# A change to a kernel

A Trainium2 kernel in raw Bass. Each change is traced through the code before it is run; then its result is given, and at the end why.

## The inputs

The reference program's inputs, by name, type and shape:

~~~text
L0_attn_x: float32 [4, 256, 256]
L0_attn_Wq: float32 [128, 256]
L0_attn_Wk: float32 [128, 256]
L0_attn_Wv: float32 [256, 256]
L0_attn_Wog: float32 [256, 256]
L0_attn_Wig: float32 [8, 256]
L0_attn_big: float32 [8]
L0_attn_Wfg: float32 [8, 256]
L0_attn_bfg: float32 [8]
L0_attn_gamma: float32 [8, 32]
L0_attn_Wout: float32 [256, 256]
L0_ffn_router_w: float32 [16, 256]
L0_ffn_expert_bias: float32 [16]
L0_ffn_gate_proj: float32 [16, 256, 224]
L0_ffn_up_proj: float32 [16, 256, 224]
L0_ffn_down_proj: float32 [16, 224, 256]
L1_attn_Wq: float32 [128, 256]
L1_attn_Wk: float32 [128, 256]
L1_attn_Wkg1: float32 [16, 256]
L1_attn_Wkg2: float32 [128, 16]
L1_attn_bkg2: float32 [128]
L1_attn_Wv: float32 [256, 256]
L1_attn_Wg: float32 [256, 256]
L1_attn_bg: float32 [256]
L1_attn_Wo: float32 [256, 256]
L1_ffn_gate_weight: float32 [32, 256]
L1_ffn_gate_up_proj: float32 [32, 192, 256]
L1_ffn_down_proj: float32 [32, 256, 96]
L1_ffn_layer_alpha: float32 []
~~~

## The kernel

This version passes the check below. Parts that the changes do not touch are left out, as marked.

~~~python
import itertools
from contextlib import ExitStack
import concourse.bass as bass
from concourse import mybir
ALU = mybir.AluOpType
ACT = mybir.ActivationFunctionType
F32 = mybir.dt.float32
F32R = mybir.dt.float32r
BF16 = mybir.dt.bfloat16
U32 = mybir.dt.uint32
I32 = mybir.dt.int32
AX_X = mybir.AxisListType.X
P = 128
BANK = 512
def build_kernel(nc, a, out):
    B, S, D = a["x"].shape
    T = B * S
    NT = T // P
    KD = D // P
    TB = S // P
    HALF = NT // 2
    NH0 = 8
    DV0 = D // NH0
    DQ0 = P // NH0
    CAP = 15.0
    EPS_M = 1e-6
    NH1 = 16
    DV1 = D // NH1
    DK1 = P // NH1
    GATE_NORM = 16.0
    KSCALE = 128.0 ** -0.5
    EPS_G = 1e-5
    EPS_LN = 1e-5
    TAU = 0.05
    E0, I0 = a["gateup0"].shape[0], a["gateup0"].shape[2] // 2
    PAIR, QUAD = 2, 4
    E1, I1 = a["gateup1"].shape[0] * QUAD, a["gateup1"].shape[2] // 2 // QUAD
    V0, O0, Q0, K0, IG0, FG0 = 0, D, 2 * D, 2 * D + P, 2 * D + 2 * P, 2 * D + 2 * P + 32
    W0C = FG0 + 32
    V1, G1, Q1, K1, Z1 = 0, D, 2 * D, 2 * D + P, 2 * D + 2 * P
    W1C = Z1 + P
    with ExitStack() as ctx:
        def sb(name, shape, dt=F32):
            return ctx.enter_context(nc.sbuf_tensor(name, shape, dt))
        def sem(name):
            return ctx.enter_context(nc.semaphore(name))
        PS = ctx.enter_context(nc.psum_tensor("PS", [P, 8, BANK], F32))
        def bank(n):
            return PS[:, n, :]
        TOP0 = 4
        SLOT_TILES = (T * TOP0 - E0) // P + E0
        TABLE = 48
        xg = nc.dram_tensor("xg", (E0 * T, D), F32).ap()
        yg = nc.dram_tensor("yg", (SLOT_TILES * P, D), F32).ap()
        ident = sb("ident", [P, P])
        identb = sb("identb", [P, P], BF16)
        futb = sb("futb", [P, P], BF16)
        zb = sb("zb", [P, BANK], BF16)
        head_masks = sb("head_masks", [P, 4])
        gate_b = sb("gate_b", [P, 2])
        gate_bs = sb("gate_bs", [P, 2])
        gamma = sb("gamma", [P, KD])
        bias_r0 = sb("bias_r0", [P, E0])
        alpha = sb("alpha", [P, 1])
        bkg = sb("bkg", [P, 1])
        bg = sb("bg", [1, D])
        wkg2 = sb("wkg2", [16, P])
        iota_e = sb("iota_e", [P, E1])
        first8 = sb("first8", [P, 8])
        sums = sb("sums", [P, E0 + E1 + NH1])
        wr_sum = sums[:, 0:E0 + E1]
        head_sum = sums[:, E0 + E1:E0 + E1 + NH1]
        block2 = sb("block2", [P, 2, 2 * NH1])
        sel0 = sb("sel0", [P, B * NH0], F32R)
        rep1 = sb("rep1", [P, 8, P], F32R)
        earlier = sb("earlier", [P, P], BF16)
# ... lines 77 to 84 stand in the diff
        XL = sb("XL", [P, KD, T], F32R)
        HTH, HTL = XH, XL
        OGATE = sb("OGATE", [P, NT, D])
        HC = sb("HC", [P, NT, D])
        QT = sb("QT", [P, T])
        LT = QT[0:2 * (E0 + E1), :]
        VXC = NT * NH0 * (DV0 + 1)
        FA_WORDS = KD * T + KD * W0C + VXC + DV0 + 2 * T + KD * D + 2 * BANK
        SQ = sb("SQ", [P, 4, D])
        FA = sb("FA", [P, FA_WORDS])
        at = 0
        def take(n):
            nonlocal at
            at += n
            return FA[:, at - n:at]
        XT = take(KD * T).rearrange("p (k t) -> p k t", k=KD)
        W0T = take(KD * W0C).rearrange("p (k n) -> p k n", k=KD)
        VXF = take(VXC + DV0)
        VX = VXF[:, 0:VXC].rearrange("p (t h v) -> p t h v", t=NT, h=NH0)
        KTE = take(T)
        KTO = take(T)
        AOT = take(2 * BANK).rearrange("p (n c) -> p n c", n=2)
        WO0T = take(KD * D).rearrange("p (k n) -> p k n", k=KD)
        at = 0
        DEC = take(T)
        KT = take(T)
        STATE = take(2 * T).rearrange("p (s t) -> p s t", s=2)
        QS = take(2 * T).rearrange("p (s t) -> p s t", s=2)
        OT = take(KD * T).rearrange("p (k t) -> p k t", k=KD)
        GLA_WORDS = at
        packed_at = FA[:, 0:NT * E0 * TOP0].rearrange("p (t e k) -> p t e k", t=NT, e=E0)
        packed_sum = FA[:, 512:512 + NT * TOP0]
        packed_off = FA[:, 576:576 + E0]
        passed = FA[0:1, 1024:1024 + TABLE * E0].rearrange("p (i e) -> p i e", i=TABLE)
# ... lines 119 to 127 stand in the diff
        MD = 2 * D
        SLOT = 2 * MG + 2 * MD
        EW3 = sb("EW3", [P, 2 * SLOT + max(2 * KD * W0C, 2 * KD * T)], F32R)
        RA = EW3[:, 2 * SLOT:]
        W3 = EW3[:, 0:3 * SLOT].rearrange("p (s c) -> p s c", s=3)
        W0H = RA[:, 0:KD * W0C].rearrange("p (k n) -> p k n", k=KD)
        W0L = RA[:, KD * W0C:2 * KD * W0C].rearrange("p (k n) -> p k n", k=KD)
        VTH = RA[:, 0:KD * T].rearrange("p (k t) -> p k t", k=KD)
        VTL = RA[:, KD * T:2 * KD * T].rearrange("p (k t) -> p k t", k=KD)
        DR = D + E0
        WO0H = sb("WO0H", [P, KD, DR], F32R)
        WO0L = sb("WO0L", [P, KD, DR], F32R)
        W1T = XB[:, :, :].rearrange("p t d -> p (t d)")[:, 0:KD * W1C].rearrange("p (k n) -> p k n", k=KD)
        W1H = sb("W1H", [P, KD, W1C], F32R)
        W1L = sb("W1L", [P, KD, W1C], F32R)
        WO1T = HC[:, 0:KD, :]
        WO1H = sb("WO1H", [P, KD, D], F32R)
        WO1L = sb("WO1L", [P, KD, D], F32R)
        WRT = sb("WRT", [P, KD, E0 + E1])
        WRC = E0 + E1
        WRS = sb("WRS", [P, KD, 2 * WRC], F32R)
        GI = sb("GI", [P, S])
        GF = sb("GF", [P, S])
        slots_f = GI[:, 0:NT * TOP0]
        ranked = GF[:, 0:HALF * E0 * TOP0].rearrange("p (t e k) -> p t e k", t=HALF, e=E0)
        etiles, elast, efirst = [GI[:, NT * TOP0 + n * E0:NT * TOP0 + (n + 1) * E0] for n in range(3)]
        NL = sb("NL", [P, S])
        AS = sb("AS", [P, S])
        MX = sb("MX", [P, S])
        rolled = NL[:, 0:P]
# ... lines 158 to 178 left out
        EQ = sb("EQ", [P, NT, E1])
# ... lines 180 to 183 left out
        slots, packed = [tix[:].rearrange("p t k -> p (t k)")[:, c:c + NT * TOP0] for c in (0, NT * TOP0)]
# ... lines 185 to 191 left out
        round_mark = sb("round_mark", [P, 3])
# ... lines 193 to 224 left out
        packed_ready = sem("packed_ready")
# ... lines 226 to 274 left out
        sil_done = sem("sil_done")
        h_ready = sem("h_ready")
        ht_done = sem("ht_done")
        hhi_done = sem("hhi_done")
        hlo_done = sem("hlo_done")
        dn_done = sem("dn_done")
        g_mm = sem("g_mm")
        g_read = sem("g_read")
        kg_abs = sem("kg_abs")
        kg_ln = sem("kg_ln")
        kg_log_sigmoid = sem("kg_log_sigmoid")
        dec_ready = sem("dec_ready")
        z_ready = sem("z_ready")
        vt_mm = sem("vt_mm")
        vt_hi = sem("vt_hi")
        vt_lo = sem("vt_lo")
        og_mm = sem("og_mm")
        og_silu = sem("og_silu")
        vr_mm = sem("vr_mm")
        d1_done = sem("d1_done")
        s_done = sem("s_done")
        qs_done = sem("qs_done")
        qs_last = sem("qs_last")
        o_mm = sem("o_mm")
        qs_used = sem("qs_used")
        zero_set = sem("zero_set")
        xg_zero = sem("xg_zero")
        mask_ready = sem("mask_ready")
        rank_mm = sem("rank_mm")
        slots_ready = sem("slots_ready")
        tables_ready = sem("tables_ready")
# ... lines 306 to 312 stand in the diff
        sx_lo = sem("sx_lo")
        sgu_done = sem("sgu_done")
        ssil_done = sem("ssil_done")
        sh_ready = sem("sh_ready")
        sht_done = sem("sht_done")
        shh_done = sem("shh_done")
        shl_done = sem("shl_done")
# ... lines 320 to 325 stand in the diff
            def link(self, ins):
                ins.then_inc(self.s, 1)
                self.n += 1
                self.eng.wait_ge(self.s, self.n)
            def mark(self, ins):
                ins.then_inc(self.s, 1)
                self.n += 1
                return self.n
            def need(self, n):
                self.eng.wait_ge(self.s, n)
        def y_bank(t):
            return bank((2, 3, 4, 5, 6, 7, 0, 1)[t])
        def col(ap, n):
            return ap.unsqueeze(2).broadcast_to([P, ap.shape[1], n])
        def wait_past(eng, s, count):
            if not isinstance(count, int) or count > 0:
                eng.wait_ge(s, count)
        def wait_x(eng, n, t):
            before = (n - 1) * (NT // 2)
            if t // 2 % 2:
                eng.wait_ge(x_act, NT + before + 2 * (t // 4) + t % 2 + 1)
            else:
                eng.wait_ge(x_dve, before + 2 * (t // 4) + t % 2 + 1)
        class Moe:
            def __init__(self, n, E, I, pair, parts, chunks, top):
                self.n, self.E, self.I, self.pair, self.parts = n, E // (pair * parts), I * pair, pair, parts
                self.group = pair * parts
                self.top = top
                self.units = NT
                self.total = self.E * self.units
                self.body = 2 * self.units
# ... lines 357 to 366 left out
            def buffers(self, par):
# ... lines 368 to 374 left out
                else:
                    g = [FA[:, 0:n], RA[:, 0:n], RA[:, n:2 * n]]
                    d = [FA[:, GLA_WORDS:GLA_WORDS + self.dcols], RA[:, 2 * n:2 * n + self.dcols],
# ... lines 378 to 420 left out
        def _(sp):
            sp.dma_start(XT, a["xT"].rearrange("(k p) t -> p k t", p=P)).then_inc(ld_xt, 16)
            sp.dma_start(W0T, a["w0T"].rearrange("(k p) n -> p k n", p=P)).then_inc(ld_w0, 16)
            consts = [(ident[:], a["ident"]), (identb[:], a["identb"]), (futb[:], a["futb"]),
                      (head_masks[:], a["head_masks"]), (gate_b[:], a["gate_b"]), (gamma[:], a["gamma"]),
                      (bias_r0[:], a["bias_r0"]), (alpha[:], a["alpha"]), (bkg[:], a["bkg"]), (bg[:], a["bg"]),
# ... lines 427 to 435 left out
            def load_expert(m, e, par, free_at):
# ... lines 437 to 440 left out
                sp.dma_start(land_g.rearrange("p (k c) -> p k c", k=KD),
                             gate_up[bass.ds(e, 1)].rearrange("o (k p) i -> p (o k) i", p=P)
                             ).then_inc(ld_exp[par], 16)
                sp.dma_start(land_d.rearrange("p (c d) -> p c d", d=D),
                             src[bass.ds(e, 1)].rearrange("o (c p) d -> p (o c) d", p=m.IP)
# ... lines 446 to 459 left out
        def _(pool):
# ... lines 461 to 471 left out
            ch.link(pool.memset(round_mark[:], 0.0))
# ... lines 473 to 483 left out
            def split_expert(m, par, loaded, free_at, ordinal):
# ... lines 485 to 487 left out
                pool.tensor_tensor(round_mark[:, 0:1], round_mark[:, 1:2], round_mark[:, 2:3], ALU.add)
# ... lines 489 to 500 left out
                    pool.wait_ge(vo_mm, NT)
                split_expert(m, e, loads * (e // 2 + 1), None, e)
            pool.tensor_tensor(round_mark[:, 0:1], round_mark[:, 1:2], round_mark[:, 2:3], ALU.add).then_inc(gu_split, 3)
            ch.n += 6
            for t in range(NT):
                pool.wait_ge(hc_ready, t + 1)
                pool.tensor_tensor(OGATE[:, t, :], OGATE[:, t, :], HC[:, t, :], ALU.mult).then_inc(og_ready, 1)
            split(BGH, BGL, bg[:]).then_inc(w_split, 1)
            chained = ch.n - 6
            pool.wait_ge(xg_zero, 16)
            for t in range(NT):
                if t % HALF == 0:
                    pool.wait_ge(slots_ready, t // HALF + 1)
                pool.wait_ge(x_act, t + 1)
                for k in range(TOP0):
                    n = t * TOP0 + k
                    pool.indirect_dma_start(
                        out=xg, out_offset=bass.IndirectOffsetOnAxis(ap=slots[:, n:n + 1], axis=0),
                        in_=XB[:, t, :], in_offset=None).then_inc(scattered, 16)
            pool.wait_ge(tables_ready, 1)
            for e in range(3, m.E):
                free_at = pool.value_load(tiles_to[0:1, e - 3:e - 2], min_val=1, max_val=SLOT_TILES)
                g, gh, gl, d, dh, dl = m.slot(e)
                pool.wait_ge(ld_exp[e % 2], loads * (e // 2 + 1))
                pool.wait_ge(sgu_done, free_at)
                pool.tensor_tensor(round_mark[:, 0:1], round_mark[:, 1:2], round_mark[:, 2:3], ALU.add)
                pool.tensor_scalar(gh, g, 1.0, 0.0, ALU.mult, ALU.add).then_inc(pool_chain, 1)
                pool.wait_ge(pool_chain, chained + 2 * e + 1)
                pool.tensor_tensor(gl, g, gh.bitcast(F32), ALU.subtract).then_inc(gu_split, 1)
                pool.wait_ge(tiles_done, free_at)
                pool.tensor_tensor(round_mark[:, 0:1], round_mark[:, 1:2], round_mark[:, 2:3], ALU.add)
# ... lines 532 to 548 stand in the diff
            pool.wait_ge(q_ready, 4)
            g, gh, gl, d, dh, dl = m.buffers(0)
            done = chained + 2 * EB[1]
            for v in range(DV1):
                pool.wait_ge(s_done, v + 1)
                if v >= 2:
                    pool.wait_ge(qs_used, v - 1)
                c = slice(BANK if v == DV1 - 1 else 0, T)
                pool.tensor_tensor(QS[:, v % 2, c], STATE[:, v % 2, c], QT[:, c], ALU.mult).then_inc(qs_done, 1)
                if v == 1:
                    pool.wait_ge(ld_exp[0], had + loads)
                    pool.tensor_scalar(gh, g, 1.0, 0.0, ALU.mult, ALU.add).then_inc(pool_chain, 1)
                if v == 3:
                    pool.tensor_scalar(dh, d, 1.0, 0.0, ALU.mult, ALU.add).then_inc(pool_chain, 1)
                if v in (5, 7):
                    pool.wait_ge(pool_chain, done + 1)
                    c = slice((v - 5) // 2 * m.gcols // 2, (v - 3) // 2 * m.gcols // 2)
                    pool.tensor_tensor(gl[:, c], g[:, c], gh[:, c].bitcast(F32), ALU.subtract)
                if v == 9:
                    pool.wait_ge(pool_chain, done + 2)
                    pool.tensor_tensor(dl, d, dh.bitcast(F32), ALU.subtract).then_inc(exp_split, 1)
            pool.wait_ge(weights_ready, 2)
            split_expert(m, 1, had + loads, None, EB[1] + 1)
            with pool.Fori(1, m.E // 2) as i:
                for par in range(2):
                    split_expert(m, par, i * loads + (had + loads),
                                 i * m.body + (UB[1] + (par + 1) * m.units - m.body), i * 2 + (EB[1] + par))
        @block.scalar
        def _(act):
            ch = Counter(act, act_chain)
            warmed = itertools.count()
            def warm(func):
                c = next(warmed)
                act.activation(act_scratch[:, c:c + 1], ident[:, 0:1], func)
            act.wait_ge(ld_xt, 16)
            for k in range(KD):
                act.activation(XH[:, k, :], XT[:, k, :], ACT.Copy).then_inc(xt_hi, 1)
            act.wait_ge(v_centred, 1)
            act.activation(W0H[:, :, V0:V0 + D], W0T[:, :, V0:V0 + D], ACT.Copy).then_inc(w0v_hi, 1)
            act.wait_ge(gate_bias, 1)
            act.wait_ge(gate_mm, 1)
            act.activation(GI[:], bank(0)[:, 0:S], ACT.Tanh, bias=gate_bs[:, 0:1], scale=1.0 / CAP).then_inc(tanh_done, 1)
            act.wait_ge(zero_set, 1)
            act.dma_start(xg.rearrange("(n p) d -> p n d", p=P),
                          EQ[:].rearrange("p t e -> p (t e)").unsqueeze(1).broadcast_to([P, E0 * NT, D])
                          ).then_inc(xg_zero, 16)
            ch.link(act.activation(GF[:], bank(1)[:, 0:S], ACT.Tanh, bias=gate_bs[:, 1:2], scale=1.0 / CAP))
            ch.link(act.activation(GF[:], GF[:], ACT.Exp, scale=-CAP))
            act.activation(GF[:], GF[:], ACT.Ln, bias=1.0).then_inc(soft_done, 1)
            act.wait_ge(qk_mm, 2)
            for hf in range(2):
                act.activation(QT[:, hf * BANK:(hf + 1) * BANK], bank(2 + hf), ACT.Copy).then_inc(q_ready, 1)
            act.wait_ge(ones_set, 1)
            for t in range(NT):
                act.wait_ge(vo_mm, t + 1)
                act.activation(VX[:, t, :, 0:DV0], bank(6 + t % 2)[:, 0:D].rearrange("p (h v) -> p h v", h=NH0), ACT.Copy)
                act.activation(OGATE[:, t, :], bank(6 + t % 2)[:, D:2 * D], ACT.Sigmoid).then_inc(vo_done, 1)
            act.wait_ge(nl_ready, 1)
            act.activation(NL[:], NL[:], ACT.Exp).then_inc(floor_ready, 1)
            act.wait_ge(at_ready, 1)
            def square(t):
                act.wait_ge(hc_ready, t + 1)
                if t >= 4:
                    act.wait_ge(sq_read, t - 3)
                act.activation(SQ[:, t % 4, :], HC[:, t, :], ACT.Square).then_inc(sq_done, 1)
            def turned_hi(p):
                act.wait_ge(tp_done, p + 1)
                act.activation(HTH[:, :, 2 * p * P:(2 * p + 2) * P], bank(p % 2).rearrange("p (k c) -> p k c", k=KD), ACT.Copy
                               ).then_inc(hi_done, 1)
            def half_x(f):
                for t in range(f * HALF, (f + 1) * HALF):
                    act.wait_ge(lg_ready, t + 1)
                    act.activation(XB[:, t, :], y_bank(t)[:, 0:D], ACT.Identity, bias=nb[:, t:t + 1],
                                   scale=rstd[:, t:t + 1]).then_inc(x_act, 1)
            def half_rstd(f):
                tiles = slice(f * HALF, (f + 1) * HALF)
                act.wait_ge(ln_var, f + 1)
                act.activation(rstd[:, tiles], rv[:, tiles], ACT.Sqrt).then_inc(ln_rstd, 1)
            for u in range((B + 1) * NH0):
# ... lines 628 to 669 left out
                warm(ACT.Exp)
            def evacuate_logits():
                act.wait_ge(rt_mm, 1)
                act.activation(LT[:, 0:BANK], bank(0)[0:2 * WRC, :], ACT.Copy).then_inc(lt_read, 1)
            def router_exp(n, E):
                act.wait_ge(rt_max, n + 1)
                act.activation(PR[:, :, 0:E], LG[:, :, 0:E], ACT.Exp).then_inc(rt_exp, 1)
                warm(ACT.Silu)
            def moe_act(m):
                IP, I = m.IP, m.I
                def silu(pos, u, j):
                    s, q = (pos * m.parts + j) % 2, m.part(u, j)
                    act.wait_ge(gu_done, q + 1)
                    wait_past(act, h_ready, q - 1)
                    act.activation(SIL[:, s, 0:I], bank(s)[:, 0:I], ACT.Silu).then_inc(sil_done, 1)
                def hi(pos, u):
                    s = pos % 2
                    act.wait_ge(ht_done, u + 1)
                    wait_past(act, dn_done, u - 1)
                    act.activation(EHH[0:IP, s, 0:m.IC * P], bank(2 + s)[0:IP, 0:m.IC * P], ACT.Copy).then_inc(hhi_done, 1)
                run_units(act, m, silu, [(hi, 1)])
            room = xg.rearrange("(n p) d -> n p d", p=P)
            rows = {}
            row_regs = [act.alloc_register(f"row{j}") for j in range(ROWS_AT_ONCE)]
            def load_tile(i):
                if i % ROWS_AT_ONCE == 0:
                    act.load(row_regs, tile_rows[0:1, i:i + ROWS_AT_ONCE])
                    for j, reg in enumerate(row_regs):
                        rows[i + j] = act.snap(reg, min_val=0, max_val=E0 * NT - 1)
                act.dma_start(XG[:, i % 4, :], room[bass.ds(rows[i], 1)].rearrange("o p d -> p (o d)")
                              ).then_inc(xg_ld[i % 4], 16)
            def store_tile(i):
                act.wait_ge(y_evac, i + 1)
                act.dma_start(yg[i * P:(i + 1) * P, :], YO[:, i % 4, :]).then_inc(yg_st[i % 4], 16)
            def sparse_act():
                I, IP, IC, N = MOES[0].I, MOES[0].IP, MOES[0].IC, SLOT_TILES
                def tokens_hi(i):
                    act.wait_ge(sx_tp, i + 1)
                    c = slice((i % 8) * P, (i % 8 + 1) * P)
                    act.activation(XH[:, :, c], bank(2 + i % 2)[:, 0:D].rearrange("p (k c) -> p k c", k=KD), ACT.Copy
                                   ).then_inc(sx_hi, 1)
                act.wait_ge(tables_ready, 1)
                act.wait_ge(scattered, 16 * NT * TOP0)
                for i in range(3):
                    load_tile(i)
                tokens_hi(0)
                for i in range(N + 3):
                    if i + 1 < N:
                        tokens_hi(i + 1)
                    if i + 3 < N:
                        if i >= 1:
                            act.wait_ge(sx_tp, i)
                        load_tile(i + 3)
                    if i < N:
                        act.wait_ge(sgu_done, i + 1)
                        if i >= 2:
                            act.wait_ge(sh_ready, i - 1)
                        act.activation(SIL[:, i % 2, 0:I], bank(i % 2)[:, 0:I], ACT.Silu).then_inc(ssil_done, 1)
                    if 0 <= i - 1 < N:
                        v = i - 1
                        act.wait_ge(sht_done, v + 1)
                        if v >= 2:
                            act.wait_ge(tiles_done, v - 1)
                        act.activation(EHH[0:IP, v % 2, 0:IC * P], bank(4 + v % 2)[0:IP, 0:IC * P], ACT.Copy
                                       ).then_inc(shh_done, 1)
                    if 0 <= i - 3 < N:
                        store_tile(i - 3)
                    if 0 <= i - 2 < N:
                        v = i - 2
                        act.wait_ge(tiles_done, v + 1)
                        if v >= 4:
                            act.wait_ge(yg_st[v % 4], 16 * (v // 4))
                        act.activation(YO[:, v % 4, :], bank(6 + v % 2)[:, 0:D], ACT.Copy).then_inc(y_evac, 1)
            def layernorm_pairs(dst, hi):
                warm(ACT.Sqrt)
                for p in range(NT // 2):
# ... lines 746 to 748 left out
                    if p % 2:
                        act.wait_ge(ln_bias, LN_BASE[1] + p + 1)
                        for t in (2 * p, 2 * p + 1):
                            act.activation(dst[:, t, :], XB[:, t, :], ACT.Identity, bias=nb[:, t:t + 1],
# ... lines 753 to 767 left out
            act.activation(t3[:, :, 0:TOP0], t1[:, :, 0:TOP0], ACT.Exp).then_inc(rt_exp, 1)
# ... lines 769 to 809 left out
            layernorm(2, XB)
# ... lines 811 to 816 left out
        def _(dve):
            ch = Counter(dve, dve_chain)
            dve.memset(zb[:], 0.0).then_inc(zb_set, 1)
            dve.memset(EQ[:], 0.0).then_inc(zero_set, 1)
# ... lines 821 to 892 left out
            def early_guess():
                dve.wait_ge(sq_read, HALF)
                ch.link(dve.tensor_scalar(early, early, NH0 / D, EPS_M, ALU.mult, ALU.add))
                ch.link(dve.tensor_scalar(early_scale.bitcast(I32), early.bitcast(I32), -0.5, 1597463007.0, ALU.mult, ALU.add))
# ... lines 897 to 943 left out
            def half_picks(f):
# ... lines 945 to 953 left out
                shape = [P, HALF, E0, TOP0]
                with nc.allow_low_precision(reason="the picks are zero or one"):
                    ch.link(dve.tensor_tensor(picks[:, tiles], iota_e[:, 0:E0].unsqueeze(1).unsqueeze(3).broadcast_to(shape),
                                              tif[:, tiles, 0:TOP0].unsqueeze(2).broadcast_to(shape), ALU.is_equal))
                    dve.tensor_reduce(chosen[:, f * HALF * E0:(f + 1) * HALF * E0].rearrange("p (t e) -> p t e", t=HALF),
                                      picks[:, tiles], AX_X, ALU.add).then_inc(mask_ready, 1)
            def half_slots(f):
                n, shape = HALF * TOP0, [P, HALF, E0, TOP0]
                dve.wait_ge(rank_mm, f + 1)
                ranks = bank(2 + f)[:, 0:HALF * E0].rearrange("p (t e) -> p t e", t=HALF)
                ch.link(dve.tensor_tensor(ranked, picks[:, f * HALF:(f + 1) * HALF], ranks.unsqueeze(3).broadcast_to(shape),
# ... lines 965 to 968 left out
            def dispatch_constants():
                dve.memset(onesb, 1.0)
                dve.tensor_scalar(room_first, iota_e[0:1, 0:E0], float(T), None, ALU.mult)
# ... lines 972 to 974 left out
                ch.link(dve.tensor_scalar(tile_no[:, E1:TABLE], iota_e[0:1, 0:TABLE - E1], float(E1), None, ALU.add))
# ... lines 976 to 1093 left out
            def route1():
# ... lines 1095 to 1098 left out
                f8 = first8[:].unsqueeze(1).broadcast_to([P, NT, 8])
# ... lines 1100 to 1107 left out
            def combine(m, i):
# ... lines 1109 to 1115 left out
                each = lambda x: x[:, :, 0:k].unsqueeze(2).broadcast_to(shape)
                eq = EQ[:].rearrange("p t e -> p (t e)")[:, 0:NT * (e1 - e0) * k].rearrange(
# ... lines 1118 to 1120 left out
                if i % 3 == 0:
                    ins = dve.tensor_tensor(eq, iota_e[:, e0:e1].unsqueeze(1).unsqueeze(3).broadcast_to(shape),
# ... lines 1123 to 1129 left out
            def moe_dve(m):
                I, IP = m.I, m.IP
                W = I // m.pair
                def gate_up(pos, u, part):
# ... lines 1134 to 1138 left out
                    for j in range(m.pair):
# ... lines 1140 to 1142 left out
                        else:
                            round_ = (u - (UB[m.n] + pos)) // m.units
                            c = CW[:, t, bass.ds(round_ * m.group + e, 1)]
# ... lines 1146 to 1155 left out
                                      ALU.subtract).then_inc(hlo_done, 1)
                run_units(dve, m, gate_up, [(lo, 1)], lambda slot: combine(m, 3 + slot))
                ch.need(combined[0])
            def tile_tables():
                counts = bank(3)[:, HALF * E0:(HALF + 1) * E0]
                big = float(1 << 23)
                ch.link(dve.tensor_scalar(etiles, counts, 63.25, 1.0 / P, ALU.add, ALU.mult))
                ch.link(dve.tensor_scalar(etiles, etiles, big, None, ALU.add))
                ch.link(dve.tensor_scalar(etiles, etiles, -big, 1.0, ALU.add, ALU.max))
                ch.link(dve.tensor_tensor_scan(elast, etiles, etiles, 0.0, ALU.add, ALU.max))
                dve.tensor_tensor(efirst, elast, etiles, ALU.subtract)
                shape = [1, TABLE, E0]
                dve.wait_ge(w_split, 5)
                dve.tensor_scalar(room_left, etiles[0:1, :], -1.0, float(NT), ALU.mult, ALU.add)
                ch.link(dve.tensor_tensor(passed, elast[0:1, :].unsqueeze(1).broadcast_to(shape),
                                          tile_no[:].unsqueeze(2).broadcast_to(shape), ALU.is_le))
                dve.tensor_reduce(tile_no_f, passed, AX_X, ALU.add)
                ch.link(dve.tensor_copy(tiles_to, elast[0:1, :]))
                ch.link(dve.tensor_scalar(tile_needs, tile_no_f, E0 - 1.0, 1.0, ALU.min, ALU.add))
                ch.link(dve.tensor_tensor(passed, passed, room_left.unsqueeze(1).broadcast_to(shape), ALU.mult))
                ch.link(dve.tensor_reduce(row_f, passed, AX_X, ALU.add))
                ch.link(dve.tensor_tensor(row_f, row_f, tile_no[:], ALU.add))
                dve.tensor_scalar(tile_rows, row_f, E0 * NT - 1.0, None, ALU.min).then_inc(tables_ready, 1)
            def pack_slots():
                shape = [P, NT, E0, TOP0]
                ch.link(dve.scalar_tensor_tensor(out=packed_off, in0=iota_e[:, 0:E0], scalar=-float(NT), in1=efirst,
                                                 op0=ALU.mult, op1=ALU.add))
                ch.link(dve.tensor_scalar(packed_off, packed_off, float(P), None, ALU.mult))
                ch.link(dve.tensor_tensor(packed_at, picks,
                                          packed_off.unsqueeze(1).unsqueeze(3).broadcast_to(shape), ALU.mult))
# ... lines 1186 to 1192 stand in the diff
                    dve.wait_ge(sx_hi, i + 1)
                    c = slice((i % 8) * P, (i % 8 + 1) * P)
                    dve.tensor_tensor(XL[:, :, c], bank(2 + i % 2)[:, 0:D].rearrange("p (k c) -> p k c", k=KD),
                                      XH[:, :, c].bitcast(F32), ALU.subtract).then_inc(sx_lo, 1)
                tokens_lo(0)
                for i in range(N + 1):
                    if i + 1 < N:
                        tokens_lo(i + 1)
                    if i < N:
                        dve.wait_ge(ssil_done, i + 1)
                        if i >= 2:
                            dve.wait_ge(sht_done, i - 1)
                        dve.tensor_tensor(HH[:, i % 2, 0:I], SIL[:, i % 2, 0:I], bank(i % 2)[:, I:2 * I], ALU.mult
                                          ).then_inc(sh_ready, 1)
                    if i >= 1:
                        v = i - 1
                        dve.wait_ge(shh_done, v + 1)
                        dve.tensor_tensor(EHL[0:IP, v % 2, 0:IC * P], bank(4 + v % 2)[0:IP, 0:IC * P],
                                          EHH[0:IP, v % 2, 0:IC * P].bitcast(F32), ALU.subtract).then_inc(shl_done, 1)
            def combine_tokens(dst, lo, hi):
# ... lines 1213 to 1221 stand in the diff
                                ins.then_inc(back_used, 1)
                            else:
                                ch.link(ins)
                        dve.wait_ge(back_used, t + 1)
                        stats = ch.mark(dve.bn_stats(st[:, t, :], XB[:, t, :]))
                    ch.need(stats)
                    for t in (2 * p, 2 * p + 1):
                        ins = dve.bn_aggr(mv[:, t, :], st[:, t, :])
                    ch.link(ins)
                    ch.link(dve.tensor_scalar(rv[:, two], mv[:, two, 1], EPS_LN, None, ALU.add))
                    dve.reciprocal(rv[:, two], rv[:, two]).then_inc(ln_var, 1)
                    dve.wait_ge(ln_rstd, LN_BASE[1] + p + 1)
                    dve.scalar_tensor_tensor(out=nb[:, two], in0=mv[:, two, 0], scalar=-1.0, in1=rstd[:, two],
                                             op0=ALU.mult, op1=ALU.mult).then_inc(ln_bias, 1)
                    if p % 2 == 0:
                        for t in (2 * p, 2 * p + 1):
                            dve.tensor_scalar(dst[:, t, :], XB[:, t, :], mv[:, t, 0:1], rstd[:, t:t + 1], ALU.subtract,
                                              ALU.mult).then_inc(x_dve, 1)
                    dve.wait_ge(hi_done, NT // 2 + p + 1)
                    ap = lambda x: x[:, :, p * 2 * P:(p + 1) * 2 * P].rearrange("p k (t c) -> p t k c", t=2)
                    for t in range(2):
                        ins = dve.tensor_tensor(ap(lo)[:, t], bank(p).rearrange("p (t k c) -> p t k c", t=2, k=KD)[:, t],
                                                ap(hi).bitcast(F32)[:, t], ALU.subtract)
                    ins.then_inc(lo_done, 1)
            dve.wait_ge(slots_ready, 2)
            dve.tensor_tensor(t1[:, :, 0:TOP0], top[:, :, 0:TOP0], top[:, :, 0:1].broadcast_to([P, NT, TOP0]),
                              ALU.subtract).then_inc(rt_max, 1)
            tile_tables()
            pack_slots()
            dve.wait_ge(rt_exp, 1)
            normalise(t2, t3, TOP0, None).then_inc(weights_ready, 1)
            dve.wait_ge(weights_ready, 1)
            sparse_dve()
            combine_tokens(XA, XL, XH)
            for hf in range(2):
                dve.wait_ge(g_mm, 3 + hf)
                dve.tensor_scalar(KG[:, hf * BANK:(hf + 1) * BANK], bank(6 + hf), bkg[:, 0:1], None,
                                  ALU.add).then_inc(g_read, 1)
            halves = [slice(hf * BANK, (hf + 1) * BANK) for hf in range(2)]
            for hf in range(2):
                dve.wait_ge(g_read, hf + 1)
                kg = KG[:, halves[hf]]
                dve.scalar_tensor_tensor(out=KGL[:, halves[hf]], in0=kg, scalar=-1.0, in1=kg, op0=ALU.mult,
                                         op1=ALU.max).then_inc(kg_abs, 1)
            def value_lo(k, b0):
                for hf in range(2):
                    dve.wait_ge(vt_hi, 2 * k + hf + 1)
                    c = slice(hf * BANK, (hf + 1) * BANK)
                    dve.tensor_tensor(VTL[:, k, c], bank(b0 + hf), VTH[:, k, c].bitcast(F32), ALU.subtract
                                      ).then_inc(vt_lo, 1)
            value_lo(0, 0)
            for hf in range(2):
                dve.wait_ge(kg_ln, hf + 1)
                kg = KG[:, halves[hf]]
                dve.scalar_tensor_tensor(out=kg, in0=kg, scalar=0.0, in1=KGL[:, halves[hf]], op0=ALU.min,
                                         op1=ALU.subtract).then_inc(kg_log_sigmoid, 1)
            def kv_product(v):
                dve.wait_ge(vr_mm, v + 1)
                dve.tensor_tensor(spread_v(v), KT, spread_v(v), ALU.mult).then_inc(d1_done, 1)
            spread_v = lambda v: PS[:, 2 * (v % 2):2 * (v % 2) + 2, :].rearrange("p k c -> p (k c)")
            dve.wait_ge(k_ready, 4)
            kv_product(0)
            dve.wait_ge(dec_ready, 2)
            ch.link(dve.memset(DEC.rearrange("p (b s) -> p b s", b=B)[:, :, 0:1], 0.0))
            for v in range(DV1):
                if v > 0:
                    kv_product(v)
                if v == LATE_VALUES_AT:
                    value_lo(1, 6)
                dve.wait_ge(d1_done, v + 1)
                if v >= 2:
                    dve.wait_ge(qs_done, v - 1)
                dve.tensor_tensor_scan(STATE[:, v % 2, :], DEC, spread_v(v), 0.0, ALU.mult, ALU.add
                                       ).then_inc(s_done, 1)
            for c in range(2):
                dve.tensor_copy(rolled[:, c * 64:(c + 1) * 64], ident[:, (1 - c) * 64:(2 - c) * 64])
            dve.wait_ge(s_done, DV1)
            dve.wait_ge(qs_used, DV1 - 2)
            dve.tensor_tensor(QS[:, (DV1 - 1) % 2, 0:BANK], STATE[:, (DV1 - 1) % 2, 0:BANK], QT[:, 0:BANK], ALU.mult
                              ).then_inc(qs_last, 1)
            dve.wait_ge(qs_used, DV1)
            ch.link(dve.tensor_copy(OT[:, 1, BANK:2 * BANK], bank(7)))
            dve.tensor_tensor(OSQ[1][:, BANK:2 * BANK], OT[:, 1, BANK:2 * BANK], OT[:, 1, BANK:2 * BANK], ALU.mult
                              ).then_inc(osq_dve, 1)
            dve.wait_ge(osq_sum, 1)
            head_var(1, NH1, EPS_G, bank(5)[:, 0:NT * NH1].rearrange("p (t h) -> p t h", t=NT))
            for p in range(NT // 2):
                dve.wait_ge(o_mm, p + 1)
                o = bank(p).rearrange("p (t v h) -> p t h v", t=2, v=DV1)
                for t in range(2):
                    ins = dve.tensor_tensor(OGATE[:, 2 * p + t, :].rearrange("p (h v) -> p h v", h=NH1), o[:, t],
                                            OGATE[:, 2 * p + t, :].rearrange("p (h v) -> p h v", h=NH1), ALU.mult)
                    ins.then_inc(og_ready, 1)
            apply_rstd(1, NH1)
            lo_parts(2, HTL, HTH)
            layernorm(2, XB, y_done, lambda p: NT + 2 * p + 2)
            lo_parts(3, XL, XH)
# ... lines 1319 to 1328 left out
        def _(pe):
# ... lines 1330 to 1374 left out
            def decays(u):
# ... lines 1376 to 1379 left out
                sel = sel0[:, n:n + 1].broadcast_to([P, P])
                pe.matmul(r[:, 0:3 * P], sel, NMD[:], start=True, stop=False, skip_group_check=True)
                own = r.rearrange("p (n c) -> p n c", c=P)[:, 0:3:2, :]
                pe.matmul(own, identb[:], futb[:].unsqueeze(1).broadcast_to([P, 2, P]), start=False, stop=True,
# ... lines 1384 to 1423 left out
            def fold_products():
# ... lines 1425 to 1428 left out
                one = VXF[:, DV0:DV0 + 1].broadcast_to([P, P])
# ... lines 1430 to 1452 left out
            def ranks(f):
# ... lines 1454 to 1458 left out
                taken = lambda t: chosen[:, t * E0:(t + 1) * E0].unsqueeze(1)
                pe.matmul(out[:, 0:HALF * E0], earlier[:], chosen[:, first * E0:(first + HALF) * E0], start=True, stop=False,
                          skip_group_check=True)
                for t in range(first + HALF - 1 + more):
                    at = max(t + 1 - first, 0)
                    n = HALF + more - at
                    pe.matmul(tiles(at, n), onesb, taken(t).broadcast_to([P, n, E0]), start=False, stop=False,
                              skip_group_check=True)
                pe.matmul(tiles(0, HALF), onesb[0:1, :], room_first.unsqueeze(1).broadcast_to([1, HALF, E0]), start=False,
# ... lines 1468 to 1534 left out
            def moe_pe(m):
                I, IP, IC = m.I, m.IP, m.IC
                base = UB[m.n]
                residual(XB)
# ... lines 1539 to 1567 left out
            def sparse_pe():
                m, N = MOES[0], SLOT_TILES
# ... lines 1570 to 1578 left out
                def look_up(i):
                    needs[i] = pe.value_load(tile_needs[0:1, i:i + 1], min_val=1, max_val=m.E)
                    pars[i] = (needs[i] + 2) % 3
                def gate_up(i):
# ... lines 1583 to 1586 left out
                    wh, wl = [W3[:, bass.ds(pars[i], 1), c:c + MG].rearrange("p o (k c) -> p (o k) c", k=KD)
# ... lines 1588 to 1596 left out
                def down(i):
# ... lines 1598 to 1602 left out
                    dh, dl = [W3[0:IP, bass.ds(pars[i], 1), c:c + MD].rearrange("p o (c d) -> p (o c) d", c=IC)
# ... lines 1604 to 1676 left out
            def output_gate(t):
# ... lines 1678 to 1685 left out
                if t % 2:
                    for part in (BGH, BGL):
                        ins = pe.matmul(b, rep1[0:1, 0, 0:1].broadcast_to([1, P]),
                                        part.unsqueeze(1).broadcast_to([1, 2, D]), start=False, stop=True,
# ... lines 1690 to 1736 left out
            transposes(3, XB, lambda t: wait_x(pe, 2, t))
            router(3, E0, E1)
            moe_pe(MOES[1])
def kernel(**inputs):
# ... lines 1741 to 1744 left out
    B, S, D = g["L0_attn_x"].shape
    P = 128
# ... lines 1747 to 1772 left out
    def rowsof(v):
        return np.ascontiguousarray(np.broadcast_to(v, (P,) + v.shape))
    wv1 = g["L1_attn_Wv"].reshape(NH1, DV1, D).transpose(1, 0, 2).reshape(D, D)
    arrays = {
        "x": g["L0_attn_x"],
        "xT": g["L0_attn_x"].reshape(B * S, D).T,
        "w0T": np.concatenate([g["L0_attn_Wv"], g["L0_attn_Wog"], g["L0_attn_Wq"], g["L0_attn_Wk"],
                               np.tile(g["L0_attn_Wig"], (4, 1)), np.tile(g["L0_attn_Wfg"], (4, 1))]).T,
        "wo0T": g["L0_attn_Wout"].T,
        "w1T": np.concatenate([wv1, g["L1_attn_Wg"], g["L1_attn_Wq"], g["L1_attn_Wk"],
                               np.tile(g["L1_attn_Wkg1"], (8, 1))]).T,
        "wo1T": g["L1_attn_Wo"].T,
        "wrT": np.concatenate([g["L0_ffn_router_w"], g["L1_ffn_gate_weight"]]).T,
        "gate_b": np.stack([np.tile(g["L0_attn_big"], P // NH0), np.tile(g["L0_attn_bfg"], P // NH0)], 1),
        "gamma": g["L0_attn_gamma"].reshape(D // P, P).T,
# ... lines 1788 to 1790 left out
        "bg": g["L1_attn_bg"].reshape(1, D),
        "wkg2T": g["L1_attn_Wkg2"].T,
# ... lines 1793 to 1817 left out
~~~

## The check

Each version is built for the chip and then run in the instruction-level simulator with its race detector on. The run must end, and the outputs must be finite and agree with the reference within bounds. A version can fail by a data race, a semaphore race, a deadlock, NaN or inf, wrong values, a read of memory that it has not written, or a refusal by the build. The simulator fills memory that was never written with NaN and refuses most reads of bytes that still belong to an earlier tile.

## Change 1, to the kernel above

~~~diff
--- before.py
+++ after.py
@@ -77,8 +77,8 @@
         tile_no = sb("tile_no", [1, TABLE])
         chosen, onesb = zb[:, 0:NT * E0], zb[:, NT * E0:NT * E0 + P]
         room_first = zb[0:1, NT * E0 + P:NT * E0 + P + E0]
-        tile_needs, tiles_to, tile_rows = [bg[:, c:c + n].bitcast(I32)
-                                           for c, n in ((0, TABLE), (TABLE, E0), (TABLE + E0, TABLE))]
+        tile_needs, tiles_to, tile_rows, stores_to = [
+            bg[:, c:c + n].bitcast(I32) for c, n in ((0, TABLE), (TABLE, E0), (TABLE + E0, TABLE), (2 * TABLE + E0, 2))]
         XA = sb("XA", [P, NT, D])
         XB = sb("XB", [P, NT, D])
         XH = sb("XH", [P, KD, T], F32R)
@@ -119,9 +119,10 @@
         tile_no_f = FA[0:1, 1024 + TABLE * E0:1024 + TABLE * E0 + TABLE]
         room_left = FA[0:1, 1856:1856 + E0]
         row_f = FA[0:1, 1920:1920 + TABLE]
+        fours = FA[0:1, 1984:1985]
         XG = FA[:, 2048:3072].rearrange("p (s d) -> p s d", s=4)
         YO = FA[:, 3072:4096].rearrange("p (s d) -> p s d", s=4)
-        GT = FA[:, 4096:4096 + 20 * D].rearrange("p (s d) -> p s d", s=20)
+        BACK = [FA[:, c:c + 4 * D].rearrange("p (s d) -> p s d", s=4) for c in (4096, 5120, 6144, 7168, 8192, 0, 1024)]
         OSQ = [SQ[:].rearrange("p a d -> p (a d)"), QS[:, 0, :]]
         KG, KGL = OT[:, 0, :], OT[:, 1, :]
         MG = KD * 2 * I0
@@ -306,7 +307,7 @@
         scattered = sem("scattered")
         xg_ld = [sem(f"xg_ld{i}") for i in range(4)]
         yg_st = [sem(f"yg_st{i}") for i in range(4)]
-        back_ld = [sem(f"back_ld{i}") for i in range(5)]
+        back_ld = [sem(f"back_ld{i}") for i in range(len(BACK))]
         gu_split = sem("gu_split")
         sx_tp = sem("sx_tp")
         sx_hi = sem("sx_hi")
@@ -320,6 +321,7 @@
         tiles_done = sem("tiles_done")
         y_evac = sem("y_evac")
         back_used = sem("back_used")
+        stored_to = sem("stored_to")
         class Counter:
             def __init__(self, eng, s):
                 self.eng, self.s, self.n = eng, s, 0
@@ -532,17 +534,23 @@
                 pool.tensor_scalar(dh, d, 1.0, 0.0, ALU.mult, ALU.add).then_inc(pool_chain, 1)
                 pool.wait_ge(pool_chain, chained + 2 * e + 2)
                 pool.tensor_tensor(dl, d, dh.bitcast(F32), ALU.subtract).then_inc(exp_split, 1)
+            pool.wait_ge(packed_ready, 1)
+            most = [16 * len(range(r, SLOT_TILES, 4)) for r in (0, 3)]
+            stores = [pool.value_load(stores_to[0:1, n:n + 1], min_val=16, max_val=most[n]) for n in range(2)]
             for r in range(4):
-                pool.wait_ge(yg_st[r], 16 * len(range(r, SLOT_TILES, 4)))
-            pool.wait_ge(packed_ready, 1)
+                pool.wait_ge(yg_st[r], stores[r // 3])
+                pool.tensor_tensor(round_mark[:, 0:1], round_mark[:, 1:2], round_mark[:, 2:3], ALU.add
+                                   ).then_inc(stored_to, 1)
+                pool.wait_ge(stored_to, r + 1)
             for t in range(NT):
-                if t >= 5:
-                    pool.wait_ge(back_used, t - 4)
+                if t >= len(BACK):
+                    pool.wait_ge(back_used, t - len(BACK) + 1)
                 for k in range(TOP0):
                     n = t * TOP0 + k
                     pool.indirect_dma_start(
-                        out=GT[:, n % 20, :], out_offset=None, in_=yg,
-                        in_offset=bass.IndirectOffsetOnAxis(ap=packed[:, n:n + 1], axis=0)).then_inc(back_ld[t % 5], 16)
+                        out=BACK[t % len(BACK)][:, k, :], out_offset=None, in_=yg,
+                        in_offset=bass.IndirectOffsetOnAxis(ap=packed[:, n:n + 1], axis=0)
+                        ).then_inc(back_ld[t % len(BACK)], 16)
             m = MOES[1]
             had = loads * (EB[1] // 2)
             pool.wait_ge(tiles_done, SLOT_TILES)
@@ -1186,7 +1194,15 @@
                 ch.link(dve.tensor_reduce(packed_sum.rearrange("p (t k) -> p t k", t=NT),
                                           packed_at.rearrange("p t e k -> p t k e"), AX_X, ALU.add))
                 ch.link(dve.tensor_tensor(packed_sum, packed_sum, slots_f, ALU.add))
-                dve.tensor_copy(packed, packed_sum).then_inc(packed_ready, 1)
+                dve.tensor_copy(packed, packed_sum)
+                last = elast[0:1, E0 - 1:E0]
+                big = float(1 << 23)
+                ch.link(dve.tensor_scalar(fours, last, 1.6, 0.25, ALU.add, ALU.mult))
+                ch.link(dve.tensor_scalar(fours, fours, big, None, ALU.add))
+                ch.link(dve.tensor_scalar(fours, fours, -big, 16.0, ALU.add, ALU.mult))
+                dve.tensor_copy(stores_to[:, 0:1], fours)
+                dve.tensor_scalar(stores_to[:, 1:2], fours, 16.0 * len(range(3, SLOT_TILES, 4)), None, ALU.min
+                                  ).then_inc(packed_ready, 1)
             def sparse_dve():
                 I, IP, IC, N = MOES[0].I, MOES[0].IP, MOES[0].IC, SLOT_TILES
                 def tokens_lo(i):
@@ -1213,9 +1229,9 @@
                 for p in range(NT // 2):
                     two = slice(2 * p, 2 * p + 2)
                     for t in (2 * p, 2 * p + 1):
-                        dve.wait_ge(back_ld[t % 5], 16 * TOP0 * (t // 5 + 1))
+                        dve.wait_ge(back_ld[t % len(BACK)], 16 * TOP0 * (t // len(BACK) + 1))
                         for k in range(TOP0):
-                            ins = dve.scalar_tensor_tensor(out=XB[:, t, :], in0=GT[:, (t * TOP0 + k) % 20, :],
+                            ins = dve.scalar_tensor_tensor(out=XB[:, t, :], in0=BACK[t % len(BACK)][:, k, :],
                                                            scalar=t2[:, t, k:k + 1], in1=XB[:, t, :], op0=ALU.mult,
                                                            op1=ALU.add)
                             if k == TOP0 - 1:
~~~

### Trace

1. Hunks in order.
 - `bg` gains a fourth view, `stores_to`, at columns 112:114.
 - `fours = FA[0:1, 1984:1985]` is new. `GT` (20 rows) becomes `BACK`, seven 4-row buffers at FA 4096, 5120, 6144, 7168, 8192, 0 and 1024.
 - `back_ld` grows from 5 to 7 semaphores, and `stored_to` is new.
 - Pool waits for `packed_ready` first, loads two counts, waits on `yg_st[0..3]` with them, and gathers into `BACK`.
 - `pack_slots` computes the counts, and `packed_ready` moves to the last of those instructions.
 - `combine_tokens` uses modulo 7 and `BACK`.

2. Sizes. `KT`, `QT` and the two 512-column halves give T = 1024, so NT = 8. `bank(6 + t % 2)[:, D:2 * D]` and the layout give D = 256, KD = 2. `packed_sum` at 512, straight after `NT * E0 * TOP0` words, fits E0 = 16. Then SLOT_TILES = 4080 // 128 + 16 = 47. FA_WORDS = 2048 + 1664 + 2112 + 32 + 2048 + 512 + 1024 = 9440. `BACK[4]` ends at 9216, the old `GT` end, so nothing leaves FA.

3. `stores_to`: TABLE + E0 + TABLE = 112, and 114 is below 256. The bytes of `bg` are still the bias until the Pool `split(BGH, BGL, bg[:])`. `dve.wait_ge(w_split, 5)` in `tile_tables` precedes every write into these views, and `pack_slots` comes later on DVE. `fours` is at 1984, after `row_f` (1920:1968) and before `XG` (2048). No overlap there.

4. Are the counts right? `fours` becomes round((last + 1.6) / 4), the 2^23 addition doing the rounding. For last = 40: 10.4 gives 10. For 41: 10.65 gives 11. For 42: 10.9 gives 11. For 43: 11.15 gives 11. For 47: 12.15 gives 12. That is ceil(last / 4), then times 16. Residues 0, 1 and 2 have 12 stores each out of 47 tiles, residue 3 has 11. `r // 3` sends residues 0 to 2 to the first count and residue 3 to the one capped by `ALU.min` at 176. `last` is at most 47, so no wait exceeds 192 or 176. Every tile below `last` is included, and residues 1, 2 and 3 may wait for a store more than needed. `sparse_act` stores all 47 tiles in any case, so each wait is met. The values lie within the bounds 16 and `most[n]`.

5. Ordering of those values on DVE. Each of the three `fours` instructions is linked before the next reads it. `elast` was linked in `tile_tables`. The two writes of `stores_to` touch different words. Does the unlinked `tensor_copy(packed, packed_sum)` reach Pool safely? The Trainium skill states that VectorE's queue is strict FIFO; a link on a later instruction follows it, and the `packed_ready` increment sits on an engine instruction after it. The small `stores_to[:, 0:1]` copy is likewise ahead of the incrementing instruction.

6. Can a partial count on `yg_st[r]` pass before its store has landed? The DMA page of the Trainium skill warns that two DMAs in flight on one semaphore can mix their increments. In `sparse_act`, `YO[:, v % 4, :]` for v >= 4 is written only after `act.wait_ge(yg_st[v % 4], 16 * (v // 4))`, and `store_tile(v)` waits for that `y_evac`. So store 4 is issued after store 0 is complete, store 44 after store 40. There is one in flight per semaphore, so 16k means k stores whole. The suspicion ends with that wait.

7. Pool issue. After each register wait a small `round_mark` add increments `stored_to`, and Pool waits for r + 1. Values run 1, 2, 3, 4. No other printed line uses `stored_to`. The gathers therefore follow all four waits. The add writes the same per-partition word each time and has legal SBUF operands.

8. Gathers now run while tiles from `last` to 46 may still be stored into `yg`. Do they read those rows? `packed` is (efirst - e * 8) * 128 plus a slot e * 1024 + rank, that is efirst * 128 + rank, with rank below the expert's etiles * 128. Every row is below last * 128. The late stores write rows from last * 128 up. The actual bytes are disjoint. A detector that charged the whole `yg` to each gather would object, but the 32 unwaited scatters into `xg` in this same kernel would then collide with each other too; they name whole `xg` and touch different rows.

9. `BACK[5]` = FA 0:1024 covers `packed_at`, `packed_sum` and `packed_off`. `BACK[6]` = FA 1024:2048 covers `passed`, `tile_no_f`, `room_left`, `row_f` and `fours`. All are read on DVE before the `packed_ready` increment, which Pool awaits before any gather. The move of that wait loses nothing. `XG` and `YO` (2048:4096) stay outside `BACK`, which matters because they are still in use during the early gathers.

10. Earlier gathers into 4096:9216 against layer 0: `VX`, `KTE`, `KTO`, `AOT` and `WO0T` lived there. Their products lead to `x_act`, which Pool awaited for all eight tiles before scattering. The raw expert landing buffers of `m.slot(e)` are in left-out lines; Pool's own loop over e = 3..15 reads them before these gathers, and the `stored_to` waits stand between. W3 lies in `EW3`, apart from FA.

11. Combine by hand. t = 0: Pool issues four gathers to `BACK[0]`, DVE waits 64. t = 3: `BACK[3]`, 64. t = 6: `BACK[6]`, 64. t = 7: Pool waits `back_used` >= 1, reuses `BACK[0]`, and DVE waits 128. `back_used` reaches 1 only after the fourth read at t = 0, so the two rounds on `back_ld[0]` do not mix. DVE's t = 0 needs nothing from t = 7: no cycle. Pool's later `tiles_done` wait is unchanged.

12. New reuse: `DEC` is FA 0:1024 and `KT` is FA 1024:2048 in the next layer. Could they be written while t = 5 or 6 is still being read? `DEC` needs `kg_log_sigmoid`, made by DVE after `combine_tokens`. `KT`'s writer is in left-out lines. If ScalarE writes it after `layernorm_pairs`, the wait `ln_bias` for p = 3 follows DVE's reads of t = 6 and 7. `DEC` closes with that order; `KT` is unseen and not guessed at.

13. Weighing. Count arithmetic, semaphore totals, early gather rows and reuse within the sparse phase all hold. The riskiest new access is the gather from `yg` beside late stores, held apart by `packed` rows below last * 128 and by the waits on `stores`. Second is `KT` over `BACK[6]`, whose writer is not printed. No printed line leads to a failure, so a pass is the forecast.

Verdict before the run: it passes the check (chance of passing: 79 in 100).

### Result

The version failed with a data race.

~~~text
RaceCondition: Single-core race (core 0)
WRITE(FA) without proper synchronization with prior op READ(FA) that updates yg_st0 to 192, but this WRITE only waited on yg_st0 >= 176. The prior op is SDMA packets on HWDGE queue of Activation (qActDynamicHW) engines 0,1,2,3,4,5,6,7,8,9,10,11,12,13,14,15 (#92 on engine 0).
Prior Instruction I-2074 : ACT DMACopy wait:S[y_evac]>=45 out=[dt.float32@yg_set+1441792:[[256, 128], [1, 256]]] in=[dt.float32@FA_set+3072:[[9440, 128], [1, 256]]] queue=qActDynamicHW mode=Copy oob_is_err=True cce_op=AluOpType.bypass single_packet=False ant_dge_precooked=True  update:S[yg_st0]+=16
Current Instruction I-3665 : DVE TensorScalarPtr wait:S[d1_done]>=2 out=[dt.float32@FA_set+3072:[[9440, 128], [1, 1024]]] in=[dt.float32@FA_set:[[9440, 128], [1, 1024]], 0, dt.float32@PS_set+1024:[[4096, 128], [1, 1024]]] op0=AluOpType.mult reverse0=False op1=AluOpType.add reverse1=False apply_transpose=False is_tensor_scalar_addr=False is_scalar_tensor_tensor=True is_tensor_tensor_scan=True negate_second_output=False  update:S[s_done]++1
~~~

## Trying a fix

The prior op, waiting for `y_evac` 45, is the store of tile 44: it reads `YO[:, 0, :]`, FA 3072:3328, and is the twelfth increment of `yg_st0`, to 192. The current op is the scan for v = 1 into `STATE[:, 1, :]`, FA 3072:4096, which covers all four `YO` slots. Its 176 matches ScalarE's wait before refilling that slot for tile 44. Formerly Pool awaited every store before any gather, and `back_ld` carried that to DVE. The change's `pool.wait_ge(yg_st[r], stores[r // 3])` may stop short, leaving final stores reading. A repair needs all four final counts before the `STATE` scans. A Pool wait after the gathers would not order `back_ld` behind it; DVE writes `STATE`, so it waits there, keeping the early gathers.

~~~diff
--- before.py
+++ after.py
@@ -1300,4 +1300,6 @@
             dve.wait_ge(dec_ready, 2)
             ch.link(dve.memset(DEC.rearrange("p (b s) -> p b s", b=B)[:, :, 0:1], 0.0))
+            for r in range(4):
+                dve.wait_ge(yg_st[r], 16 * len(range(r, SLOT_TILES, 4)))
             for v in range(DV1):
                 if v > 0:
~~~

DVE now awaits 192, 192, 192 and 176, so no store still reads `YO` when the scans write `STATE`. `sparse_act` issues all 47 stores without needing this later DVE point, so no cycle arises, and no increment exceeds those totals. Pool's `QS` writes follow `s_done` and inherit the order. The remaining risk is a left-out user of FA 3072:4096 that precedes the scans, or a later fault hidden until now; a pass is likely. Chance of passing: 86 in 100.

The patched version passed the check.

The pass confirms that full counts on `yg_st` before the `STATE` scans remove the reported race, and that no fault of the check lay hidden behind it; the patched version was not run on a chip. The patch cures the fault. It keeps the lowered Pool waits and the early gathers, and gives up only the overlap of the last stores with DVE's work after the `DEC` memset and with what waits for that work. The try asks for the counts before all the `STATE` scans, but the scan for v = 0 writes only FA 2048:3072, the words of `XG`; the counts are needed from the scan for v = 1 on.

## Why change 1 failed

The Trainium skill's DMA page gives the rule: of a DMA's completion increment only the full count, not a part of it, shows it is done, so here DVE's overwrite of the stores' source must be ordered after their full counts. The removed Pool waits gave this through the gathers. On a chip the overlap is equally unordered, yet an unwaited store fills only rows from last·128 up, which `packed` never names. The torn bytes are dead as far as the printed code shows; part of the code that computes the slots behind `packed` is left out, and this was not run on a chip.

The trace in hindsight. Step 12 went wrong. It asked about layer-1 reuse only for "`DEC` is FA 0:1024 and `KT` is FA 1024:2048", the ranges under the new buffers `BACK[5]` and `BACK[6]`. The next `take`, `STATE`, lies on `XG` and `YO`, and no step visited it. Step 9 noted that these are "still in use during the early gathers" but stopped at `BACK`.

Step 6 wrote down the wait that covers earlier stores, without asking who waits for the last store of each residue. Step 4 even counts the stores per residue and says that all 47 are issued, so the full totals were at hand. Step 13's "No printed line leads to a failure" was therefore false: the `take` order, the scan and the lowered waits are all printed. Listing what the removed `yg_st` waits protected, besides `yg`, would have led to `STATE`, where the patched version now has its waits.

Step 8's disjoint rows and the rounding in step 4 hold against the code. They show that the gathers get right data, not that `YO` is free for reuse.

To carry over. When a wait on DMA stores is lowered to the count one consumer needs, also find every later compute-engine write to the stores' source buffer, through all aliases of its bytes, and check that it is still ordered after the full increment of every store that reads those bytes.
